# A change to a kernel

A Trainium2 kernel in raw Bass. Each change is traced through the code before it is run; then its result is given, and at the end why.

## The inputs

From the reference program:

~~~python
kernel_name = 'mk_prb_d1_jaxref_r4_2d5e0e'
~~~

The reference program's inputs, by name, type and shape:

~~~text
L0_attn_x: float32 [2, 2048, 512]
L0_attn_Wq: float32 [16, 32, 32]
L0_attn_Wdkv: float32 [16, 128, 32]
L0_attn_Wuk: float32 [16, 128, 32]
L0_attn_Wuv: float32 [16, 128, 32]
L0_attn_ln_g: float32 [16, 128]
L0_attn_ln_b: float32 [16, 128]
L0_attn_Wo_h: float32 [16, 32, 32]
L0_attn_Wo: float32 [512, 512]
L0_attn_bo: float32 [512]
L0_ffn_gate_w: float32 [512, 8]
L0_ffn_gate_b: float32 [8]
L0_ffn_expert_w: float32 [8, 512, 512]
L0_ffn_expert_b: float32 [8, 512]
~~~

## The kernel

This version passes the check below. Parts that the changes do not touch are left out, as marked.

~~~python
import numpy as np
import concourse.bass as bass
from concourse import mybir
from contextlib import ExitStack
def layer_kernel(nc, x, Wq, Wdkv, Wuk, Wuv, ln_g, ln_b, Wo_h, Wo, bo,
                 gate_w, gate_b, expert_w, expert_b, out):
    f32, f16, u32, i32 = mybir.dt.float32, mybir.dt.float16, mybir.dt.uint32, mybir.dt.int32
    ALU, ACT, AX = mybir.AluOpType, mybir.ActivationFunctionType, mybir.AxisListType.X
    ds = bass.ds
    B, S, E = x.shape
    H, L, HD = Wdkv.shape
    NE = gate_w.shape[1]
    P = 128
    KB = E // P
    HK = P // HD
    CH = 512
    CT = CH // P
    NC = S // CH
    ST = S // P
    BH = B * H
    V1 = HD + 1
    SCALE = 1.0 / float(L) ** 0.5
    WS = 256.0
    TOP = 2
    NT = B * ST
    PT = -(-(NT * TOP + NE - 1) // 2) * 2
    MS = 64.0
    AHEAD_G = 4
    LOWEST = -3.0e38
    FAR = 32768.0
    EPS = 1e-5
    q_dram = nc.dram_tensor("q_pieces", (2, BH * HD, S), f16, kind="Internal").ap()
    k_dram = nc.dram_tensor("k_pieces", (2, BH * HD, S), f16, kind="Internal").ap()
    v_dram = nc.dram_tensor("v_rows", (BH, P, ST, V1), f32, kind="Internal").ap()
    xn_dram = nc.dram_tensor("xn_rows", (NT * P, 2 * E), f16, kind="Internal").ap()
    id_dram = nc.dram_tensor("token_of_place", (P * PT, 1), u32, kind="Internal").ap()
    y_dram = nc.dram_tensor("expert_rows", (PT * P, E), f32, kind="Internal").ap()
    ctx = ExitStack()
    with ctx:
        def sb(name, shape, dt):
            return ctx.enter_context(nc.sbuf_tensor(name, shape, dt))
        def sem(name):
            return ctx.enter_context(nc.semaphore(name))
# ... lines 44 to 50 left out
        bv_bc = sb("bv_bc", [P, E], f32)
        ident = sb("ident", [P, P], f32)
        ident16 = sb("ident16", [P, P], f16)
        tri = sb("tri", [P, P], f32)
# ... lines 55 to 58 left out
        eps = sb("eps", [P, 1], f32)
        ws_col = sb("ws_col", [P, 1], f32)
        deny = sb("deny", [P, P], f16)
        later = sb("later", [P, 2, 2 * P], f16)
        iota = sb("iota", [P, PT], f32)
        chosen = sb("chosen", [P, TOP, NT, NE], f16)
        place = sb("place", [P, TOP, NT], u32)
        place_at = sb("place_at", [P, TOP, NT], u32)
# ... lines 67 to 69 left out
        token_id = sb("token_id", [P, NT], u32)
        cur = sb("cur", [P, 2 * TOP], u32)
        cur_id = sb("cur_id", [P, AHEAD_G], u32)
        ids = sb("ids", [P, PT], u32)
        x_g0 = sb("x_g0", [P, 2 * E], f16)
        def carve(arena):
            at = [0]
            def take(n, dt=f32):
                w = n if dt == f32 else n // 2
                a = arena[:, at[0]:at[0] + w]
                at[0] += w
                assert at[0] <= arena.shape[1], at[0]
                return a if dt == f32 else a.bitcast(dt)
            return take
# ... lines 84 to 126 left out
        probs = [tB(2 * CH) for _ in range(4)]
        q_st = [tB(S, f16) for _ in range(2)]
        k_st = [tB(S, f16) for _ in range(2)]
        v_sb = [tB(ST * V1).rearrange("p (j f) -> p j f", j=ST) for _ in range(2)]
        ot = [tB(CH) for _ in range(2)]
        PMS = 6
        pm = sb("pm", [P, NC, CT, PMS], f32)
        mx = sb("mx", [P, NC, CT], f32)
        mx16 = sb("mx16", [P, NC, CT], f16)
        half_b = sb("half_b", [P, CT, V1], f32)
# ... lines 137 to 154 left out
        acc = [tD(E) for _ in range(B)]
        y_g = [[tD(E) for _ in range(TOP)] for _ in range(B)]
        x_g = [x_g0[:, :]] + [y_g[q // 2][q % 2].bitcast(f16) for q in range(1, AHEAD_G)]
        junk = bv_bc[:, :].rearrange("p (r c) -> p r c", r=CT)
        PS = ctx.enter_context(nc.psum_tensor("PS", [P, 8, CH], f32))
        s = {n: sem(n) for n in (
            "eb_done w_in wqo_in g_in wo_in gate_in bias_in boc_done bob_ps bob_done zeroed consts wc_ps wc_done gw_done fold_ps fold_done bk_ps bk_done bv_ps bv_done "
            "wot_ps wot_done comb_ps comb_hi comb_done gates_done dve0 "
            "bd_done x_in0 x_in1 stage_in0 stage_in1 stage_free pool_link mv_done sd4_done xn_done xh_done xl_done tp_ps "
            "xt_done y_ps q_ps g_ps prod_done var_done sd_done rs_done xr_done tr2_ps xrt_done qh_done ql_done "
            "k_ps kh_done kl_done vv_ps v_done lg_done dve_rows dve_gates x_out0 x_out1 q_out0 q_out1 k_out0 k_out1 v_out0 v_out1 "
            "ld0 ld1 b_zero s1_ps s1_done mx_done m_ps m_done s2_ps exp_done pv_done ot_done tr_ps norm_done dveB "
            "counted cnt_ps cnt_done placed dveR id_zero id_done ids_in "
            "cur_done xg_in0 xg_in1 xg_in2 xg_in3 gt_ps gT_done z_ps half_done y_done y_st0 y_st1 "
            "xc_in0 xc_in1 o_hi_done o_lo_done otp_ps oT_done proj_ps yg_in0 yg_in1 gather_at acc_done out_done0 out_done1 dveE dve_z"
        ).split()}
        def linker(engine, semaphore, base=0):
            n = [0]
            def link(ins):
                n[0] += 1
                ins.then_inc(semaphore, 1)
                engine.wait_ge(semaphore, count(base + n[0]))
            return link, n
        START = 4
        FROM_ZERO = ("id_zero", "id_done", "ids_in", "xg_in0", "xg_in1", "xg_in2", "xg_in3",
                     "yg_in0", "yg_in1")
        def count(n):
            return n + START
        def start(engine, part):
            for semaphore in [s[name] for name in s if name not in FROM_ZERO][part::5]:
                engine.sem_inc(semaphore, START)
        def wait_stored(engine):
            for h in range(2):
                engine.wait_ge(s[f"q_out{h}"], count(16 * 2 * B * NC))
                engine.wait_ge(s[f"k_out{h}"], count(16 * 2 * B * NC))
                engine.wait_ge(s[f"x_out{h}"], count(16 * B * NC))
                engine.wait_ge(s[f"v_out{h}"], count(16 * NC))
# ... lines 192 to 200 left out
        PER_IT = B * CT
        def ahead_tile(i, p, o, more):
            q = p + o
            if q < 0 or (q >= PER_IT and not more):
                return None
            ii = i + q // PER_IT
            q %= PER_IT
            return ii * PER_IT + q, q // CT, q % CT, ii
        def run_tiles(engine, step):
            for p in range(-ROWS_AHEAD, 0):
                step(0, p, True)
            with engine.Fori(0, NC - 1) as i:
                for p in range(PER_IT):
                    step(i, p, True)
            for p in range(PER_IT):
                step(NC - 1, p, False)
        QUERIES_AHEAD, TURN_AHEAD, ROWS_AHEAD = 2, 3, 4
# ... lines 218 to 229 left out
        UNITS = head_units()
        NU = len(UNITS)
        LAST = {max(k for k, un in enumerate(UNITS) if un[0] == c): c for c in range(NC)}
        FIRST = {min(k for k, un in enumerate(UNITS) if un[0] == c): c for c in range(NC)}
        PIECES = [(i, p, min(CH, P * (i + 1) - CH * p)) for i in range(ST) for p in range(i // CT + 1)]
        NP_ = len(PIECES)
        PV_LAG = 2
        S1_FROM = 5
        LEAD = range(PV_LAG + 1)
        SPAN = range(PV_LAG + 1, 2 * NU + PV_LAG + 1)
        EARLY = NP_ - 2 * S1_FROM
        def slot_pieces(k):
            if k < S1_FROM:
                return [(0, EARLY + 2 * k), (0, EARLY + 2 * k + 1)]
            return [(1, 2 * (k - S1_FROM)), (1, 2 * (k - S1_FROM) + 1)]
        CHUNK_END = {max(n for n, pc in enumerate(PIECES) if pc[0] // CT == c): c for c in range(NC)}
        def slot_max_rows(k):
            done = slot_pieces(k - 1) if k else []
            return [(ahead, CHUNK_END[n]) for ahead, n in done if n in CHUNK_END]
        assert 2 * (NU - S1_FROM) == EARLY and (NP_ - 1) // 2 * 2 + 1 == NP_ - 1
        def free_bank(kk):
            return 7 - UNITS[(kk - PV_LAG) % NU][0] % 2
        @block.sync
        def _(sp):
            start(sp, 0)
# ... lines 255 to 264 left out
            def step(i, p, more):
                at = ahead_tile(i, p, 1, more)
                if at:
                    n, u, tl, ii = at
                    sp.wait_ge(s["stage_free"], count(n - 1))
                    sp.dma_start(stage[tl % 2], ew_v[:, ds(ii * B + u, 1), tl, :].rearrange("p e o -> p (e o)")
                                 ).then_inc(s[f"stage_in{tl % 2}"], 16)
                at = ahead_tile(i, p, ROWS_AHEAD - 1, more)
                if at and at[2] == CT - 1 and more:
                    n, u, tl, ii = at
                    sp.wait_ge(s["xn_done"], count(n + 1))
                    sp.dma_start(x_in[u], x_v[u][:, ds((ii + 1) * CT, CT), :]).then_inc(s[f"x_in{u}"], 16)
                at = ahead_tile(i, p, 0, more)
                if at and at[2] % 2:
                    n, u, tl, ii = at
                    h = tl // 2
                    sp.wait_ge(s["kl_done"], count(n + 1))
                    for z, a in enumerate((k_hi, k_lo)):
                        sp.dma_start(k_v[z][u][:, :, ds(ii * CH + h * 2 * P, 2 * P)],
                                     a[:, :, h * 2 * P:(h + 1) * 2 * P]).then_inc(s[f"k_out{h}"], 16)
                    if tl == CT - 1:
                        sp.wait_ge(s["v_done"], count(n + 1))
                        sp.dma_start(v_v[u][:, :, ds(ii * (CT * V1), CT * V1)],
                                     v_st[u].rearrange("p h t f -> p h (t f)")).then_inc(s[f"v_out{u}"], 16)
                at = ahead_tile(i, p, ROWS_AHEAD, more)
                if at and at[2] % 2:
                    n, u, tl, ii = at
                    h = tl // 2
                    sp.wait_ge(s["xl_done"], count(n + 1))
                    sp.dma_start(xn_v[u][:, ds(ii * CT + h * 2, 2), :],
                                 x16[:, h * 2:h * 2 + 2].rearrange("p t z c -> p t (z c)")).then_inc(s[f"x_out{h}"], 16)
                at = ahead_tile(i, p, QUERIES_AHEAD, more)
                if at and at[2] % 2:
                    n, u, tl, ii = at
                    h = tl // 2
                    sp.wait_ge(s["ql_done"], count(n + 1))
                    for z, a in enumerate((q_hi, q_lo)):
                        sp.dma_start(q_v[z][u][:, :, ds(ii * CH + h * 2 * P, 2 * P)],
                                     a[:, :, h * 2 * P:(h + 1) * 2 * P]).then_inc(s[f"q_out{h}"], 16)
            run_tiles(sp, step)
            wait_stored(sp)
            def load_head(bh, u):
                for st, dram, order in ((q_st[u], q_dram, (0, 0, 1)), (k_st[u], k_dram, (0, 1, 0))):
                    for g, z in enumerate(order):
                        sp.dma_start(st[HD * g:HD * (g + 1), :], dram[z][ds(bh * HD, HD), :]).then_inc(s[f"ld{u}"], 16)
                sp.dma_start(v_sb[u], v_dram[ds(bh, 1), :, :, :].rearrange("o r j f -> (o r) j f")).then_inc(s[f"ld{u}"], 16)
            sp.wait_ge(s["stage_free"], count(NT))
            load_head(0, 0)
            load_head(1, 1)
            with sp.Fori(0, BH // 2 - 1) as it:
                for u in range(2):
                    sp.wait_ge(s["pv_done"], count(NU * (it * 2 + u + 1)))
                    load_head(it * 2 + u + 2, u)
            with sp.Fori(0, PT // 2) as i:
                for u in range(2):
                    sp.wait_ge(s["y_done"], count(i * 2 + u + 1))
                    sp.dma_start(y_dram[ds((i * 2 + u) * P, P), :], y_sb[u]).then_inc(s[f"y_st{u}"], 16)
            def residual(i, u):
                sp.dma_start(xc[u], xc_v[u][ds(i, 1), :, :].rearrange("t p d -> (t p) d")).then_inc(s[f"xc_in{u}"], 16)
            def result(i, u):
                sp.wait_ge(s["acc_done"], count(i * B + u + 1))
                sp.dma_start(out_v[u][ds(i, 1), :, :].rearrange("t p d -> (t p) d"), acc[u]).then_inc(s[f"out_done{u}"], 16)
            for u in range(B):
                residual(0, u)
# ... lines 329 to 337 left out
        def _(pool):
# ... lines 339 to 365 left out
            g.affine_select(out=deny[:], in_=deny[:], compare_op=ALU.not_equal, fill=FAR, base=0,
                            pattern=[[-1, P]], channel_multiplier=1)
            g.affine_select(out=later[:], in_=later[:], compare_op=ALU.is_ge, fill=-FAR, base=0,
                            pattern=[[-P, 2], [1, 2 * P]], channel_multiplier=-1).then_inc(s["consts"], 1)
            base = _n[0]
            def step(i, p, more):
                at = ahead_tile(i, p, 0, more)
                if at:
                    n, u, tl, ii = at
                    lnk, cnt = linker(pool, s["pool_link"], n + base)
                    w = stage[tl % 2]
                    pool.wait_ge(s[f"stage_in{tl % 2}"], count((ii * (PER_IT // 2) + u * (CT // 2) + tl // 2 + 1) * 16))
                    hi = w_hi[:, ds(ii * B + u, 1), tl * E:(tl + 1) * E].rearrange("p e c -> p (e c)")
                    lo = w_lo[:, ds(ii * B + u, 1), tl * E:(tl + 1) * E].rearrange("p e c -> p (e c)")
                    g.tensor_tensor(hi, w, ws_col[:].to_broadcast([P, E]), ALU.mult)
                    lnk(g.tensor_tensor(w, w, ws_col[:].to_broadcast([P, E]), ALU.mult))
                    g.tensor_tensor(lo, w, hi, ALU.subtract).then_inc(s["stage_free"], 1)
                    assert cnt[0] == 1
                at = ahead_tile(i, p, QUERIES_AHEAD, more)
                if at:
                    n, u, tl, ii = at
                    pool.wait_ge(s["rs_done"], count(n + 1))
                    pool.wait_ge(s["tr2_ps"], count(n - 1))
                    g.tensor_tensor(xr[tl % 2].rearrange("p (h d) -> p h d", h=H), xn[:, tl, :].rearrange("p (h d) -> p h d", h=H),
                                    rs[tl % 2][:].unsqueeze(2).to_broadcast([P, H, HD]), ALU.mult).then_inc(s["xr_done"], 1)
            assert CT == KB
            run_tiles(pool, step)
            pool.dma_start(id_dram.rearrange("(p t) o -> p (t o)", p=P), zero_ids[:]).then_inc(s["id_zero"], 16)
            pool.wait_ge(s["id_zero"], 16)
            pool.wait_ge(s["placed"], count(1))
            with pool.Fori(0, NT) as i:
                g.tensor_copy(cur[:, 0:TOP], place_at[:, :, ds(i, 1)].rearrange("p k o -> p (k o)"))
                g.tensor_copy(cur_id[:, 0:1], token_id[:, ds(i, 1)])
                g.drain()
                for k in range(TOP):
                    g.indirect_dma_start(out=id_dram, out_offset=bass.IndirectOffsetOnAxis(ap=cur[:, k:k + 1], axis=0),
                                         in_=cur_id[:, 0:1], in_offset=None).then_inc(s["id_done"], 16)
                pool.wait_ge(s["id_done"], (i + 1) * (16 * TOP))
            pool.wait_ge(s["id_done"], 16 * TOP * NT)
            pool.dma_start(ids[:], id_dram.rearrange("(p t) o -> p (t o)", p=P)).then_inc(s["ids_in"], 16)
            pool.wait_ge(s["ids_in"], 16)
            def gathers(i, first):
                for q in range(AHEAD_G):
                    n = i * AHEAD_G + q
                    if first and q == 1:
                        pool.wait_ge(s["norm_done"], count(NC * BH))
                    pool.wait_ge(s["gt_ps"], count(n - AHEAD_G + 1))
                    g.tensor_copy(cur_id[:, q:q + 1], ids[:, ds(n, 1)]).then_inc(s["cur_done"], 1)
                    pool.wait_ge(s["cur_done"], count(n + 1))
                    pool.sem_inc(s["gather_at"], 1)
                    g.indirect_dma_start(out=x_g[q], out_offset=None, in_=xn_dram,
                                         in_offset=bass.IndirectOffsetOnAxis(ap=cur_id[:, q:q + 1], axis=0)
                                         ).then_inc(s[f"xg_in{q}"], 16)
# ... lines 419 to 436 left out
        def _(act):
# ... lines 438 to 456 left out
            def spread(chunk):
                act.wait_ge(s["mv_done"], count(chunk + 1))
                a.activation(sd4[:], mv[:, :, 1], ACT.Sqrt, bias=eps[:]).then_inc(s["sd4_done"], 1)
            def step(i, p, more):
# ... lines 461 to 501 left out
                if at:
                    n, u, tl, ii = at
                    act.wait_ge(s["var_done"], count(n + 1))
                    act.wait_ge(s["rs_done"], count(n - 1))
                    a.activation(sd[tl % 2][:], var[tl % 2][:], ACT.Sqrt, bias=eps[:], scale=1.0 / WS).then_inc(s["sd_done"], 1)
                at = ahead_tile(i, p, ROWS_AHEAD + 1, more)
                if at and at[2] == 0:
                    spread(at[3] * B + at[1])
            spread(0)
            run_tiles(act, step)
            def max_row(sh, w, c, bank):
                act.wait_ge(s["m_ps"], count(sh * NC + c + 1))
                a.activation(q_st[w][3 * HD:3 * HD + 1, c * CH:(c + 1) * CH], PS[3 * HD:3 * HD + 1, bank, :],
                             ACT.Copy).then_inc(s["m_done"], 1)
            def heads(it, more, span):
                for kk in span:
                    if kk < 2 * NU or more:
                        c, j, (wa, wb), off, _m = UNITS[kk % NU]
                        act.wait_ge(s["s2_ps"], count(it * (2 * NU) + kk + 1))
                        act.wait_ge(s["pv_done"], count(it * (2 * NU) + kk - 3))
                        z = PS[:, 2 + 2 * (kk % 2):4 + 2 * (kk % 2), :].rearrange("p a s -> p (a s)")
                        a.activation(probs[kk % 4][:, 0:off + wb], z[:, 0:off + wb], ACT.Exp,
                                     scale=SCALE).then_inc(s["exp_done"], 1)
                        u, k = divmod(kk, NU)
                        for ahead, cc in slot_max_rows(k):
                            if u + ahead < 2 or more:
                                max_row(it * 2 + u + ahead, (u + ahead) % 2, cc, free_bank(kk))
                    pk = kk - PV_LAG
                    if 0 <= pk < 2 * NU and pk % NU in LAST:
                        q = (pk // NU) * NC + LAST[pk % NU]
                        act.wait_ge(s["pv_done"], count(it * (2 * NU) + pk + 1))
                        act.wait_ge(s["tr_ps"], count(it * (2 * NC) + q - 1))
                        a.activation(ot[q % 2][0:2 * HD + V1, :], PS[0:2 * HD + V1, 6 + q % 2, :], ACT.Copy).then_inc(s["ot_done"], 1)
            for c in range(NC - 1):
                max_row(0, 0, c, 7)
            heads(0, True, LEAD)
            with act.Fori(0, BH // 2 - 1) as it:
                heads(it, True, SPAN)
            heads(BH // 2 - 1, False, SPAN)
            def turned(n, u):
                act.wait_ge(s["gt_ps"], count(n + 1))
                act.wait_ge(s["z_ps"], count(n - 1))
                a.activation(xg_T[u].rearrange("p z k c -> p (z k c)"),
                             PS[:, 4 + 2 * u:6 + 2 * u, :].rearrange("p z c -> p (z c)"), ACT.Copy).then_inc(s["gT_done"], 1)
            with act.Fori(0, PT // 2) as i:
                for u in range(2):
                    turned(i * 2 + u, u)
            def first_piece(i, u):
                n = i * B + u
                act.wait_ge(s["otp_ps"], count(n - 1))
                a.activation(o16[u][:, 0].rearrange("p (h d) -> p h d", h=H),
                             attn[:, ds(i, 1), u * H:(u + 1) * H, :].rearrange("p t h d -> p (t h) d"),
                             ACT.Copy).then_inc(s["o_hi_done"], 1)
            def turned_heads(n, u):
                act.wait_ge(s["otp_ps"], count(n + 1))
                act.wait_ge(s["proj_ps"], count(n - 1))
                a.activation(oT[u].rearrange("p z k c -> p (z k c)"),
                             PS[:, 4 + 2 * u:6 + 2 * u, :].rearrange("p z c -> p (z c)"), ACT.Copy).then_inc(s["oT_done"], 1)
# ... lines 560 to 568 left out
        def _(dve):
# ... lines 570 to 585 left out
            def per_head(t):
                return t.rearrange("p (h d) -> p h d", h=H)
# ... lines 588 to 629 left out
            def step(i, p, more):
# ... lines 631 to 676 left out
                if at and at[2] == CT - 1:
                    lnk, cnt = linker(dve, s["dve_gates"], (ii * B + u) * 2)
                    dve.wait_ge(s["g_ps"], count(n + 1))
                    G = PS[:, 7, 0:CT * 2 * NE].rearrange("p (t z e) -> p t z e", t=CT, z=2)
# ... lines 681 to 738 left out
            for e in range(NE):
                lnk(v.scalar_tensor_tensor(out=r_exp, in0=iota[:], scalar=r_cum[:, e:e + 1], in1=r_exp,
                                           op0=ALU.is_ge, op1=ALU.add))
            v.tensor_scalar(expert_of[:], r_exp, float(NE - 1), None, ALU.min).then_inc(s["placed"], 1)
            dve.wait_ge(s["stage_free"], count(NT))
            wait_stored(dve)
            for w in range(2):
                v.memset(k_st[w][3 * HD:3 * HD + 1, :].bitcast(f32), float(np.full(2, -MS, np.float16).view(np.float32)[0]))
            v.memset(pm[:], LOWEST)
            v.memset(PS[:, 6:8, :], 0.0).then_inc(s["b_zero"], 1)
            dve.wait_ge(s["b_zero"], count(1))
            def piece(sh, n):
                i, p, w = PIECES[n]
                c, r = divmod(i, CT)
                seq = sh * NP_ + n
                dve.wait_ge(s["s1_ps"], count(seq + 1))
                bank = n % 2
                if p < i // CT:
                    ins = v.reduce_max(pm[:, c, r, p:p + 1], PS[:, bank, 0:w], AX)
                else:
                    v.reduce_max(pm[:, c, r, p:p + 1], PS[:, bank, 0:w - P + 1], AX)
                    ins = v.tensor_tensor_reduce(out=junk[:, r, :], in0=PS[:, bank, w - P:w], in1=tri[:], scale=1.0,
                                                 scalar=LOWEST, op0=ALU.add, op1=ALU.max,
                                                 accum_out=pm[:, c, r, PMS - 1:PMS])
                ins.then_inc(s["s1_done"], 1)
                if n in CHUNK_END:
                    dve.wait_ge(s["s1_done"], count(seq + 1))
                    v.reduce_max(mx[:, c, :], pm[:, c, :, :], AX).then_inc(s["mx_done"], 1)
                    dve.wait_ge(s["mx_done"], count((sh * NC + c) * 2 + 1))
                    v.tensor_scalar(mx16[:, c, :], mx[:, c, :], 1.0 / MS, None, ALU.mult).then_inc(s["mx_done"], 1)
            def norm(it, q):
                lnk, cnt = linker(dve, s["dveB"], (it * (2 * NC) + q) * 3)
                dve.wait_ge(s["tr_ps"], count(it * (2 * NC) + q + 1))
                T = PS[:, 6 + q % 2, 0:CT * (2 * HD + V1)].rearrange("p (t f) -> p t f", t=CT)
                dve.wait_ge(s["norm_done"], count(it * (2 * NC) + q))
                lnk(v.tensor_copy(half_b[:], T[:, :, 2 * HD:2 * HD + V1]))
                lnk(v.tensor_tensor(whole[:], T[:, :, 0:V1], half_b[:], ALU.add))
                lnk(v.reciprocal(rden[:], whole[:, :, HD:V1]))
                u, c = divmod(q, NC)
                v.tensor_tensor(attn[:, CT * c:CT * (c + 1), ds(it * 2 + u, 1), :].rearrange("p t o d -> p t (o d)"),
                                whole[:, :, 0:HD], rden[:].to_broadcast([P, CT, HD]), ALU.mult).then_inc(s["norm_done"], 1)
            def heads(it, more, span):
                for kk in span:
                    u, k = divmod(kk, NU)
                    if kk < 2 * NU or more:
                        for ahead, n in slot_pieces(k):
                            if u + ahead < 2 or more:
                                piece(it * 2 + u + ahead, n)
                    pk = kk - PV_LAG - 1
                    if pk >= 0 and pk % NU in LAST:
                        norm(it, (pk // NU) * NC + LAST[pk % NU])
            for n in range(EARLY):
                piece(0, n)
            heads(0, True, LEAD)
# ... lines 793 to 808 left out
            def second_piece(i, u):
                n = i * B + u
                dve.wait_ge(s["o_hi_done"], count(n + 1))
                v.tensor_tensor(o16[u][:, 1].rearrange("p (h d) -> p h d", h=H),
                                attn[:, ds(i, 1), u * H:(u + 1) * H, :].rearrange("p t h d -> p (t h) d"),
                                o16[u][:, 0].rearrange("p (h d) -> p h d", h=H), ALU.subtract).then_inc(s["o_lo_done"], 1)
# ... lines 815 to 833 left out
        def _(pe):
# ... lines 835 to 929 left out
            t.matmul(PS[:, 7, 0:NT * NE], upper[:], r_m16, start=True, stop=True)
            t.matmul(PS[:, 7, NT * NE:2 * NT * NE], ones16, r_m16, start=True, stop=True).then_inc(s["cnt_ps"], 1)
            pe.wait_ge(s["cnt_done"], count(1))
            pe.wait_ge(s["b_zero"], count(1))
            def piece(sh, w, n, first):
                i, p, wd = PIECES[n]
                if not (first and n < 2):
                    pe.wait_ge(s["s1_done"], count(sh * NP_ + n - 1))
                t.matmul(PS[:, n % 2, 0:wd], q_st[w][0:3 * HD, i * P:(i + 1) * P], k_st[w][0:3 * HD, p * CH:p * CH + wd],
                         start=True, stop=True).then_inc(s["s1_ps"], 1)
            def max_row(sh, w, c, normed, bank, copied):
                pe.wait_ge(s["mx_done"], count((sh * NC + c + 1) * 2))
                pe.wait_ge(s["ot_done"], count(copied))
                pe.wait_ge(s["norm_done"], count(normed))
                pe.wait_ge(s["m_done"], count(sh * NC + c))
                for r in range(CT):
                    last = t.matmul(PS[3 * HD:3 * HD + 1, bank, r * P:(r + 1) * P], mx16[:, c, r:r + 1], ident16[:],
                                    start=True, stop=True)
                last.then_inc(s["m_ps"], 1)
            def heads(it, more, span):
                made = 0
                rows = 0
                for kk in span:
                    u, k = divmod(kk, NU)
                    if kk < 2 * NU or more:
                        c, j, wds, off, diag = UNITS[k]
                        pe.wait_ge(s["exp_done"], count(it * (2 * NU) + kk - 1))
                        if k in FIRST:
                            pe.wait_ge(s["m_done"], count((it * 2 + u) * NC + c + 1))
                        z = PS[:, 2 + 2 * (kk % 2):4 + 2 * (kk % 2), :].rearrange("p a s -> p (a s)")
                        beside = [(ahead, n) for ahead, n in slot_pieces(k) if u + ahead < 2 or more]
                        if k == S1_FROM and beside:
                            pe.wait_ge(s[f"ld{1 - u}"], count((it + 1 + u) * LOADS))
                        for a in range(2):
                            at = a * off
                            last = t.matmul(z[:, at:at + wds[a]], k_st[u % 2][0:3 * HD + 1, (j + a) * P:(j + a + 1) * P],
                                            q_st[u % 2][0:3 * HD + 1, (c + 1) * CH - wds[a]:(c + 1) * CH],
                                            start=True, stop=not diag)
                            if diag:
                                wm = 2 * P if (c, j, a) == (0, 0, 1) else P
                                last = t.matmul(z[:, at:at + wm], deny[:], later[:, int(wm > P), 0:wm], start=False, stop=True)
                            if a == 0 and beside:
                                ahead, n = beside[0]
                                piece(it * 2 + u + ahead, (u + ahead) % 2, n, False)
                        last.then_inc(s["s2_ps"], 1)
                    else:
                        beside = []
                    pk = kk - PV_LAG
                    piece_first = 0 <= pk and (pk < 2 * NU or more) and pk % NU in FIRST
                    if beside and piece_first:
                        ahead, n = beside[1]
                        piece(it * 2 + u + ahead, (u + ahead) % 2, n, False)
                    if 0 <= pk and (pk < 2 * NU or more):
                        pu, p_ = divmod(pk, NU)
                        c, j, wds, off, _m = UNITS[p_]
                        pe.wait_ge(s["exp_done"], count(it * (2 * NU) + pk + 1))
                        if p_ in FIRST:
                            pe.wait_ge(s["norm_done"], count(it * (2 * NC) + pu * NC + c - 1))
                            pe.wait_ge(s["m_done"], count(it * (2 * NC) + NC - 1 + rows))
                        for a in range(2):
                            rows_ = slice(2 * HD * a, 2 * HD * a + V1)
                            last = t.matmul(PS[rows_, 6 + c % 2, CH - wds[a]:CH], v_sb[pu % 2][:, j + a, :],
                                            probs[pk % 4][:, a * off:a * off + wds[a]],
                                            start=p_ in FIRST, stop=p_ in LAST)
                        last.then_inc(s["pv_done"], 1)
                    if beside and not piece_first:
                        ahead, n = beside[1]
                        piece(it * 2 + u + ahead, (u + ahead) % 2, n, False)
                    if kk < 2 * NU or more:
                        for ahead, cc in slot_max_rows(k):
                            if u + ahead < 2 or more:
                                max_row(it * 2 + u + ahead, (u + ahead) % 2, cc, it * (2 * NC) + made, free_bank(kk),
                                        it * (2 * NC) + (pk // NU) * NC + UNITS[pk % NU][0])
                                rows += 1
                    tk = kk - PV_LAG - 1
                    if tk >= 0 and tk % NU in LAST:
                        q = (tk // NU) * NC + LAST[tk % NU]
                        pe.wait_ge(s["ot_done"], count(it * (2 * NC) + q + 1))
                        pe.wait_ge(s["m_done"], count(it * (2 * NC) + NC - 1 + rows))
                        for r in range(CT):
                            W_ = 2 * HD + V1
                            last = t.transpose(PS[:, 6 + q % 2, r * W_:(r + 1) * W_], ot[q % 2][0:W_, r * P:(r + 1) * P], ident[0:W_, 0:W_])
                        last.then_inc(s["tr_ps"], 1)
                        made += 1
            LOADS = 7 * 16
            pe.wait_ge(s["ld0"], count(LOADS))
            for n in range(EARLY):
                piece(0, 0, n, True)
                if n in CHUNK_END:
                    max_row(0, 0, CHUNK_END[n], 0, 7, 0)
            heads(0, True, LEAD)
            with pe.Fori(0, BH // 2 - 1) as it:
                heads(it, True, SPAN)
            heads(BH // 2 - 1, False, SPAN)
            pe.wait_ge(s["norm_done"], count(NC * BH))
            def turn(n, i, q):
                u = q % 2
# ... lines 1027 to 1079 left out
_INS = ["x", "Wq", "Wdkv", "Wuk", "Wuv", "ln_g", "ln_b", "Wo_h", "Wo", "bo", "gate_w", "gate_b", "expert_w", "expert_b"]
def kernel(L0_attn_x, L0_attn_Wq, L0_attn_Wdkv, L0_attn_Wuk, L0_attn_Wuv, L0_attn_ln_g, L0_attn_ln_b, L0_attn_Wo_h,
# ... lines 1082 to 1090 left out
    for name, value in zip(_INS, given):
        a = _np.ascontiguousarray(value)
        arrays[f"in_{name}"] = a
        args.append(nc.dram_tensor(f"in_{name}", a.shape, _mybir.dt.from_np(a.dtype), kind="ExternalInput").ap())
    out = nc.dram_tensor("out_0", tuple(L0_attn_x.shape), _mybir.dt.float32, kind="ExternalOutput").ap()
# ... lines 1096 to 1099 left out
~~~

## The check

Each version is built for the chip and then run in the instruction-level simulator with its race detector on. The run must end, and the outputs must be finite and agree with the reference within bounds. A version can fail by a data race, a semaphore race, a deadlock, NaN or inf, wrong values, a read of memory that it has not written, or a refusal by the build. The simulator fills memory that was never written with NaN and refuses most reads of bytes that still belong to an earlier tile. The race detector takes semaphore waits and drains, with what follows from them, as order. Queue order serves between TensorE's matmuls and transposes, except in the row-tile case below; on another engine it does not order a compute instruction's write after an earlier compute instruction's read, whatever the distance. It also counts as data races, when nothing orders them, two engines on one PSUM bank and 32-partition quadrant, reads included; two matmuls from different row tiles of one tiling mode into one bank and quadrant; and two Pool instructions in which different Q7 cores both read or both write the same 16 partitions, the cores being counted from each operand's start partition. A wait on an engine's compute instruction covers its earlier compute instructions. Most reads of SBUF or PSUM bytes last written under another tensor's name are refused, padding included.

## Change 1, to the kernel above

~~~diff
--- before.py
+++ after.py
@@ -59,7 +59,7 @@
         eps = sb("eps", [P, 1], f32)
         ws_col = sb("ws_col", [P, 1], f32)
         deny = sb("deny", [P, P], f16)
-        later = sb("later", [P, 2, 2 * P], f16)
+        later = sb("later", [P, P], f16)
         iota = sb("iota", [P, PT], f32)
         chosen = sb("chosen", [P, TOP, NT, NE], f16)
         place = sb("place", [P, TOP, NT], u32)
@@ -129,7 +129,7 @@
         k_st = [tB(S, f16) for _ in range(2)]
         v_sb = [tB(ST * V1).rearrange("p (j f) -> p j f", j=ST) for _ in range(2)]
         ot = [tB(CH) for _ in range(2)]
-        PMS = 6
+        PMS = NC
         pm = sb("pm", [P, NC, CT, PMS], f32)
         mx = sb("mx", [P, NC, CT], f32)
         mx16 = sb("mx16", [P, NC, CT], f16)
@@ -155,7 +155,6 @@
         acc = [tD(E) for _ in range(B)]
         y_g = [[tD(E) for _ in range(TOP)] for _ in range(B)]
         x_g = [x_g0[:, :]] + [y_g[q // 2][q % 2].bitcast(f16) for q in range(1, AHEAD_G)]
-        junk = bv_bc[:, :].rearrange("p (r c) -> p r c", r=CT)
         PS = ctx.enter_context(nc.psum_tensor("PS", [P, 8, CH], f32))
         s = {n: sem(n) for n in (
             "eb_done w_in wqo_in g_in wo_in gate_in bias_in boc_done bob_ps bob_done zeroed consts wc_ps wc_done gw_done fold_ps fold_done bk_ps bk_done bv_ps bv_done "
@@ -163,7 +162,8 @@
             "bd_done x_in0 x_in1 stage_in0 stage_in1 stage_free pool_link mv_done sd4_done xn_done xh_done xl_done tp_ps "
             "xt_done y_ps q_ps g_ps prod_done var_done sd_done rs_done xr_done tr2_ps xrt_done qh_done ql_done "
             "k_ps kh_done kl_done vv_ps v_done lg_done dve_rows dve_gates x_out0 x_out1 q_out0 q_out1 k_out0 k_out1 v_out0 v_out1 "
-            "ld0 ld1 b_zero s1_ps s1_done mx_done m_ps m_done s2_ps exp_done pv_done ot_done tr_ps norm_done dveB "
+            "ld0 ld1 b_zero s1_ps s1_done mx_done small_at m16_done row_in0 row_in1 row_in2 row_in3 s2_ps exp_done mask_at mask_done "
+            "pv_done ot_done tr_ps halves_done norm_done dveB "
             "counted cnt_ps cnt_done placed dveR id_zero id_done ids_in "
             "cur_done xg_in0 xg_in1 xg_in2 xg_in3 gt_ps gT_done z_ps half_done y_done y_st0 y_st1 "
             "xc_in0 xc_in1 o_hi_done o_lo_done otp_ps oT_done proj_ps yg_in0 yg_in1 gather_at acc_done out_done0 out_done1 dveE dve_z"
@@ -234,21 +234,20 @@
         PIECES = [(i, p, min(CH, P * (i + 1) - CH * p)) for i in range(ST) for p in range(i // CT + 1)]
         NP_ = len(PIECES)
         PV_LAG = 2
-        S1_FROM = 5
-        LEAD = range(PV_LAG + 1)
-        SPAN = range(PV_LAG + 1, 2 * NU + PV_LAG + 1)
+        S1_FROM = 8
+        LEAD = range(PV_LAG + 2)
+        SPAN = range(PV_LAG + 2, 2 * NU + PV_LAG + 2)
         EARLY = NP_ - 2 * S1_FROM
+        DIAG = {k: d for d, k in enumerate(k for k, un in enumerate(UNITS) if un[4])}
+        ND = len(DIAG)
         def slot_pieces(k):
             if k < S1_FROM:
                 return [(0, EARLY + 2 * k), (0, EARLY + 2 * k + 1)]
             return [(1, 2 * (k - S1_FROM)), (1, 2 * (k - S1_FROM) + 1)]
         CHUNK_END = {max(n for n, pc in enumerate(PIECES) if pc[0] // CT == c): c for c in range(NC)}
-        def slot_max_rows(k):
-            done = slot_pieces(k - 1) if k else []
-            return [(ahead, CHUNK_END[n]) for ahead, n in done if n in CHUNK_END]
+        def slot_chunks(k):
+            return [(ahead, CHUNK_END[n]) for ahead, n in slot_pieces(k) if n in CHUNK_END]
         assert 2 * (NU - S1_FROM) == EARLY and (NP_ - 1) // 2 * 2 + 1 == NP_ - 1
-        def free_bank(kk):
-            return 7 - UNITS[(kk - PV_LAG) % NU][0] % 2
         @block.sync
         def _(sp):
             start(sp, 0)
@@ -308,13 +307,33 @@
                     for g, z in enumerate(order):
                         sp.dma_start(st[HD * g:HD * (g + 1), :], dram[z][ds(bh * HD, HD), :]).then_inc(s[f"ld{u}"], 16)
                 sp.dma_start(v_sb[u], v_dram[ds(bh, 1), :, :, :].rearrange("o r j f -> (o r) j f")).then_inc(s[f"ld{u}"], 16)
+            def max_row(sh, w, c):
+                sp.wait_ge(s["m16_done"], count(sh * NC + c + 1))
+                with nc.allow_non_contiguous_dma(reason="a column of maxima becomes a row"):
+                    for r in range(CT):
+                        sp.dma_start(q_st[w][3 * HD:3 * HD + 1, c * CH + r * P:c * CH + (r + 1) * P],
+                                     mx16[:, c, r:r + 1]).then_inc(s[f"row_in{c}"], 16)
+            def head_moves(sh, u, loads, more):
+                max_row(sh, u, 2)
+                if loads:
+                    sp.wait_ge(s["pv_done"], count(NU * sh))
+                    load_head(sh + 1, 1 - u)
+                max_row(sh, u, 3)
+                if more:
+                    max_row(sh + 1, 1 - u, 0)
+                    max_row(sh + 1, 1 - u, 1)
             sp.wait_ge(s["stage_free"], count(NT))
             load_head(0, 0)
             load_head(1, 1)
-            with sp.Fori(0, BH // 2 - 1) as it:
+            max_row(0, 0, 0)
+            max_row(0, 0, 1)
+            for u in range(2):
+                head_moves(u, u, u > 0, True)
+            with sp.Fori(1, BH // 2 - 1) as it:
                 for u in range(2):
-                    sp.wait_ge(s["pv_done"], count(NU * (it * 2 + u + 1)))
-                    load_head(it * 2 + u + 2, u)
+                    head_moves(it * 2 + u, u, True, True)
+            head_moves(BH - 2, 0, True, True)
+            head_moves(BH - 1, 1, False, False)
             with sp.Fori(0, PT // 2) as i:
                 for u in range(2):
                     sp.wait_ge(s["y_done"], count(i * 2 + u + 1))
@@ -366,7 +385,7 @@
             g.affine_select(out=deny[:], in_=deny[:], compare_op=ALU.not_equal, fill=FAR, base=0,
                             pattern=[[-1, P]], channel_multiplier=1)
             g.affine_select(out=later[:], in_=later[:], compare_op=ALU.is_ge, fill=-FAR, base=0,
-                            pattern=[[-P, 2], [1, 2 * P]], channel_multiplier=-1).then_inc(s["consts"], 1)
+                            pattern=[[-1, P]], channel_multiplier=1).then_inc(s["consts"], 1)
             base = _n[0]
             def step(i, p, more):
                 at = ahead_tile(i, p, 0, more)
@@ -393,16 +412,46 @@
             pool.dma_start(id_dram.rearrange("(p t) o -> p (t o)", p=P), zero_ids[:]).then_inc(s["id_zero"], 16)
             pool.wait_ge(s["id_zero"], 16)
             pool.wait_ge(s["placed"], count(1))
-            with pool.Fori(0, NT) as i:
-                g.tensor_copy(cur[:, 0:TOP], place_at[:, :, ds(i, 1)].rearrange("p k o -> p (k o)"))
-                g.tensor_copy(cur_id[:, 0:1], token_id[:, ds(i, 1)])
-                g.drain()
-                for k in range(TOP):
-                    g.indirect_dma_start(out=id_dram, out_offset=bass.IndirectOffsetOnAxis(ap=cur[:, k:k + 1], axis=0),
-                                         in_=cur_id[:, 0:1], in_offset=None).then_inc(s["id_done"], 16)
-                pool.wait_ge(s["id_done"], (i + 1) * (16 * TOP))
+            def write_id(n):
+                k, i = n % TOP, n // TOP
+                g.indirect_dma_start(out=id_dram, out_offset=bass.IndirectOffsetOnAxis(ap=place_at[:, k, i:i + 1], axis=0),
+                                     in_=token_id[:, i:i + 1], in_offset=None).then_inc(s["id_done"], 16)
+            def small_max(sh, c):
+                pool.wait_ge(s["mx_done"], count(sh * NC + c + 1))
+                pool.wait_ge(s[f"row_in{c}"], count(sh * 16 * CT))
+                pool.sem_inc(s["small_at"], 1)
+                g.tensor_scalar(mx16[:, c, :], mx[:, c, :], 1.0 / MS, None, ALU.mult).then_inc(s["m16_done"], 1)
+            nought = g.to_reg(0.0)
+            def mask(it, kk):
+                c, j, _w, off, _m = UNITS[kk % NU]
+                pool.wait_ge(s["exp_done"], count(it * (2 * NU) + kk + 1))
+                pool.sem_inc(s["mask_at"], 1)
+                both = probs[kk % 4][:, 0:2 * off].rearrange("p (a s) -> p a s", a=2)
+                wm, step = (2 * P, -P) if (c, j) == (0, 0) else (P, 0)
+                g.affine_select(out=both[:, :, 0:wm], in_=both[:, :, 0:wm], compare_op=ALU.is_ge, fill=nought, base=0,
+                                pattern=[[step, 2], [1, wm]], channel_multiplier=-1).then_inc(s["mask_done"], 1)
+            def heads(it, more, span, ids_from):
+                for n, kk in enumerate(span):
+                    if kk < 2 * NU or more:
+                        u, k = divmod(kk, NU)
+                        if k in DIAG:
+                            mask(it, kk)
+                        for ahead, c in slot_chunks(k):
+                            if u + ahead < 2 or more:
+                                small_max(it * 2 + u + ahead, c)
+                    if ids_from is not None and ids_from + n < TOP * NT:
+                        write_id(ids_from + n)
+            for c in range(NC - 1):
+                small_max(0, c)
+            heads(0, True, LEAD, None)
+            heads(0, True, SPAN, 0)
+            heads(1, True, SPAN, len(SPAN))
+            assert 2 * len(SPAN) >= TOP * NT
             pool.wait_ge(s["id_done"], 16 * TOP * NT)
             pool.dma_start(ids[:], id_dram.rearrange("(p t) o -> p (t o)", p=P)).then_inc(s["ids_in"], 16)
+            with pool.Fori(2, BH // 2 - 1) as it:
+                heads(it, True, SPAN, None)
+            heads(BH // 2 - 1, False, SPAN, None)
             pool.wait_ge(s["ids_in"], 16)
             def gathers(i, first):
                 for q in range(AHEAD_G):
@@ -509,10 +558,6 @@
                     spread(at[3] * B + at[1])
             spread(0)
             run_tiles(act, step)
-            def max_row(sh, w, c, bank):
-                act.wait_ge(s["m_ps"], count(sh * NC + c + 1))
-                a.activation(q_st[w][3 * HD:3 * HD + 1, c * CH:(c + 1) * CH], PS[3 * HD:3 * HD + 1, bank, :],
-                             ACT.Copy).then_inc(s["m_done"], 1)
             def heads(it, more, span):
                 for kk in span:
                     if kk < 2 * NU or more:
@@ -522,18 +567,19 @@
                         z = PS[:, 2 + 2 * (kk % 2):4 + 2 * (kk % 2), :].rearrange("p a s -> p (a s)")
                         a.activation(probs[kk % 4][:, 0:off + wb], z[:, 0:off + wb], ACT.Exp,
                                      scale=SCALE).then_inc(s["exp_done"], 1)
-                        u, k = divmod(kk, NU)
-                        for ahead, cc in slot_max_rows(k):
-                            if u + ahead < 2 or more:
-                                max_row(it * 2 + u + ahead, (u + ahead) % 2, cc, free_bank(kk))
                     pk = kk - PV_LAG
                     if 0 <= pk < 2 * NU and pk % NU in LAST:
                         q = (pk // NU) * NC + LAST[pk % NU]
                         act.wait_ge(s["pv_done"], count(it * (2 * NU) + pk + 1))
                         act.wait_ge(s["tr_ps"], count(it * (2 * NC) + q - 1))
                         a.activation(ot[q % 2][0:2 * HD + V1, :], PS[0:2 * HD + V1, 6 + q % 2, :], ACT.Copy).then_inc(s["ot_done"], 1)
-            for c in range(NC - 1):
-                max_row(0, 0, c, 7)
+                    hk = kk - PV_LAG - 2
+                    if hk >= 0 and hk % NU in LAST:
+                        q = (hk // NU) * NC + LAST[hk % NU]
+                        act.wait_ge(s["tr_ps"], count(it * (2 * NC) + q + 1))
+                        act.wait_ge(s["norm_done"], count(it * (2 * NC) + q))
+                        T = PS[:, 6 + q % 2, 0:CT * (2 * HD + V1)].rearrange("p (t f) -> p t f", t=CT)
+                        a.activation(half_b[:], T[:, :, 2 * HD:2 * HD + V1], ACT.Copy).then_inc(s["halves_done"], 1)
             heads(0, True, LEAD)
             with act.Fori(0, BH // 2 - 1) as it:
                 heads(it, True, SPAN)
@@ -750,28 +796,18 @@
             def piece(sh, n):
                 i, p, w = PIECES[n]
                 c, r = divmod(i, CT)
-                seq = sh * NP_ + n
-                dve.wait_ge(s["s1_ps"], count(seq + 1))
-                bank = n % 2
-                if p < i // CT:
-                    ins = v.reduce_max(pm[:, c, r, p:p + 1], PS[:, bank, 0:w], AX)
-                else:
-                    v.reduce_max(pm[:, c, r, p:p + 1], PS[:, bank, 0:w - P + 1], AX)
-                    ins = v.tensor_tensor_reduce(out=junk[:, r, :], in0=PS[:, bank, w - P:w], in1=tri[:], scale=1.0,
-                                                 scalar=LOWEST, op0=ALU.add, op1=ALU.max,
-                                                 accum_out=pm[:, c, r, PMS - 1:PMS])
-                ins.then_inc(s["s1_done"], 1)
+                dve.wait_ge(s["s1_ps"], count(sh * NP_ + n + 1))
+                v.reduce_max(pm[:, c, r, p:p + 1], PS[:, n % 2, 0:w], AX).then_inc(s["s1_done"], 1)
                 if n in CHUNK_END:
-                    dve.wait_ge(s["s1_done"], count(seq + 1))
+                    dve.wait_ge(s["s1_done"], count(sh * NP_ + n + 1))
+                    dve.wait_ge(s["m16_done"], count(sh * NC + c + 1 - NC))
                     v.reduce_max(mx[:, c, :], pm[:, c, :, :], AX).then_inc(s["mx_done"], 1)
-                    dve.wait_ge(s["mx_done"], count((sh * NC + c) * 2 + 1))
-                    v.tensor_scalar(mx16[:, c, :], mx[:, c, :], 1.0 / MS, None, ALU.mult).then_inc(s["mx_done"], 1)
             def norm(it, q):
-                lnk, cnt = linker(dve, s["dveB"], (it * (2 * NC) + q) * 3)
+                lnk, cnt = linker(dve, s["dveB"], (it * (2 * NC) + q) * 2)
                 dve.wait_ge(s["tr_ps"], count(it * (2 * NC) + q + 1))
+                dve.wait_ge(s["halves_done"], count(it * (2 * NC) + q + 1))
                 T = PS[:, 6 + q % 2, 0:CT * (2 * HD + V1)].rearrange("p (t f) -> p t f", t=CT)
                 dve.wait_ge(s["norm_done"], count(it * (2 * NC) + q))
-                lnk(v.tensor_copy(half_b[:], T[:, :, 2 * HD:2 * HD + V1]))
                 lnk(v.tensor_tensor(whole[:], T[:, :, 0:V1], half_b[:], ALU.add))
                 lnk(v.reciprocal(rden[:], whole[:, :, HD:V1]))
                 u, c = divmod(q, NC)
@@ -784,9 +820,9 @@
                         for ahead, n in slot_pieces(k):
                             if u + ahead < 2 or more:
                                 piece(it * 2 + u + ahead, n)
-                    pk = kk - PV_LAG - 1
-                    if pk >= 0 and pk % NU in LAST:
-                        norm(it, (pk // NU) * NC + LAST[pk % NU])
+                    hk = kk - PV_LAG - 2
+                    if hk >= 0 and hk % NU in LAST:
+                        norm(it, (hk // NU) * NC + LAST[hk % NU])
             for n in range(EARLY):
                 piece(0, n)
             heads(0, True, LEAD)
@@ -935,88 +971,64 @@
                 i, p, wd = PIECES[n]
                 if not (first and n < 2):
                     pe.wait_ge(s["s1_done"], count(sh * NP_ + n - 1))
-                t.matmul(PS[:, n % 2, 0:wd], q_st[w][0:3 * HD, i * P:(i + 1) * P], k_st[w][0:3 * HD, p * CH:p * CH + wd],
-                         start=True, stop=True).then_inc(s["s1_ps"], 1)
-            def max_row(sh, w, c, normed, bank, copied):
-                pe.wait_ge(s["mx_done"], count((sh * NC + c + 1) * 2))
-                pe.wait_ge(s["ot_done"], count(copied))
-                pe.wait_ge(s["norm_done"], count(normed))
-                pe.wait_ge(s["m_done"], count(sh * NC + c))
-                for r in range(CT):
-                    last = t.matmul(PS[3 * HD:3 * HD + 1, bank, r * P:(r + 1) * P], mx16[:, c, r:r + 1], ident16[:],
-                                    start=True, stop=True)
-                last.then_inc(s["m_ps"], 1)
+                diag = p == i // CT
+                last = t.matmul(PS[:, n % 2, 0:wd], q_st[w][0:3 * HD, i * P:(i + 1) * P], k_st[w][0:3 * HD, p * CH:p * CH + wd],
+                                start=True, stop=not diag)
+                if diag:
+                    last = t.matmul(PS[:, n % 2, wd - P:wd], deny[:], later[:], start=False, stop=True)
+                last.then_inc(s["s1_ps"], 1)
             def heads(it, more, span):
-                made = 0
-                rows = 0
                 for kk in span:
                     u, k = divmod(kk, NU)
+                    beside = []
                     if kk < 2 * NU or more:
-                        c, j, wds, off, diag = UNITS[k]
+                        c, j, wds, off, _m = UNITS[k]
                         pe.wait_ge(s["exp_done"], count(it * (2 * NU) + kk - 1))
                         if k in FIRST:
-                            pe.wait_ge(s["m_done"], count((it * 2 + u) * NC + c + 1))
+                            pe.wait_ge(s[f"row_in{c}"], count((it * 2 + u + 1) * 16 * CT))
                         z = PS[:, 2 + 2 * (kk % 2):4 + 2 * (kk % 2), :].rearrange("p a s -> p (a s)")
                         beside = [(ahead, n) for ahead, n in slot_pieces(k) if u + ahead < 2 or more]
                         if k == S1_FROM and beside:
                             pe.wait_ge(s[f"ld{1 - u}"], count((it + 1 + u) * LOADS))
                         for a in range(2):
-                            at = a * off
-                            last = t.matmul(z[:, at:at + wds[a]], k_st[u % 2][0:3 * HD + 1, (j + a) * P:(j + a + 1) * P],
+                            last = t.matmul(z[:, a * off:a * off + wds[a]], k_st[u % 2][0:3 * HD + 1, (j + a) * P:(j + a + 1) * P],
                                             q_st[u % 2][0:3 * HD + 1, (c + 1) * CH - wds[a]:(c + 1) * CH],
-                                            start=True, stop=not diag)
-                            if diag:
-                                wm = 2 * P if (c, j, a) == (0, 0, 1) else P
-                                last = t.matmul(z[:, at:at + wm], deny[:], later[:, int(wm > P), 0:wm], start=False, stop=True)
+                                            start=True, stop=True)
                             if a == 0 and beside:
                                 ahead, n = beside[0]
                                 piece(it * 2 + u + ahead, (u + ahead) % 2, n, False)
                         last.then_inc(s["s2_ps"], 1)
-                    else:
-                        beside = []
                     pk = kk - PV_LAG
-                    piece_first = 0 <= pk and (pk < 2 * NU or more) and pk % NU in FIRST
-                    if beside and piece_first:
-                        ahead, n = beside[1]
-                        piece(it * 2 + u + ahead, (u + ahead) % 2, n, False)
                     if 0 <= pk and (pk < 2 * NU or more):
                         pu, p_ = divmod(pk, NU)
                         c, j, wds, off, _m = UNITS[p_]
-                        pe.wait_ge(s["exp_done"], count(it * (2 * NU) + pk + 1))
+                        if p_ in DIAG:
+                            pe.wait_ge(s["mask_done"], count((it * 2 + pu) * ND + DIAG[p_] + 1))
+                        else:
+                            pe.wait_ge(s["exp_done"], count(it * (2 * NU) + pk + 1))
                         if p_ in FIRST:
                             pe.wait_ge(s["norm_done"], count(it * (2 * NC) + pu * NC + c - 1))
-                            pe.wait_ge(s["m_done"], count(it * (2 * NC) + NC - 1 + rows))
                         for a in range(2):
                             rows_ = slice(2 * HD * a, 2 * HD * a + V1)
                             last = t.matmul(PS[rows_, 6 + c % 2, CH - wds[a]:CH], v_sb[pu % 2][:, j + a, :],
                                             probs[pk % 4][:, a * off:a * off + wds[a]],
                                             start=p_ in FIRST, stop=p_ in LAST)
                         last.then_inc(s["pv_done"], 1)
-                    if beside and not piece_first:
+                    if beside:
                         ahead, n = beside[1]
                         piece(it * 2 + u + ahead, (u + ahead) % 2, n, False)
-                    if kk < 2 * NU or more:
-                        for ahead, cc in slot_max_rows(k):
-                            if u + ahead < 2 or more:
-                                max_row(it * 2 + u + ahead, (u + ahead) % 2, cc, it * (2 * NC) + made, free_bank(kk),
-                                        it * (2 * NC) + (pk // NU) * NC + UNITS[pk % NU][0])
-                                rows += 1
                     tk = kk - PV_LAG - 1
                     if tk >= 0 and tk % NU in LAST:
                         q = (tk // NU) * NC + LAST[tk % NU]
                         pe.wait_ge(s["ot_done"], count(it * (2 * NC) + q + 1))
-                        pe.wait_ge(s["m_done"], count(it * (2 * NC) + NC - 1 + rows))
                         for r in range(CT):
                             W_ = 2 * HD + V1
                             last = t.transpose(PS[:, 6 + q % 2, r * W_:(r + 1) * W_], ot[q % 2][0:W_, r * P:(r + 1) * P], ident[0:W_, 0:W_])
                         last.then_inc(s["tr_ps"], 1)
-                        made += 1
             LOADS = 7 * 16
             pe.wait_ge(s["ld0"], count(LOADS))
             for n in range(EARLY):
                 piece(0, 0, n, True)
-                if n in CHUNK_END:
-                    max_row(0, 0, CHUNK_END[n], 0, 7, 0)
             heads(0, True, LEAD)
             with pe.Fori(0, BH // 2 - 1) as it:
                 heads(it, True, SPAN)
~~~

### Trace

1. The diff, hunk by hunk.
- `later` shrinks to [P, P]; `PMS` becomes NC; `junk` goes.
- Semaphores: `m_ps`, `m_done` go; `small_at`, `m16_done`, `row_in0..3`, `mask_at`, `mask_done`, `halves_done` come.
- `S1_FROM` 5 to 8; `LEAD` and `SPAN` move up by one; `DIAG`, `ND`, `slot_chunks` come; `free_bank` goes.
- SP: `max_row` moves a column of `mx16` into row 3*HD of `q_st` by DMA; `head_moves` orders rows and loads.
- Pool: the `later` pattern; identity writes straight from `place_at`/`token_id`; `small_max`; `mask` on `probs`.
- ACT: row copy removed; `half_b` copied from banks 6/7.
- DVE: `piece` is one reduce; `norm` waits for `halves_done` and runs one step later.
- PE: causal mask inside `piece`; no row matmuls; PV waits on `mask_done` or `row_in`.

2. Sizes. `max_row(sh, u, 3)` fits NC=4, S=2048, ST=16. `PIECES` has 4*(1+2+3+4)=40 entries. The old assert 2*(NU-5)=30 gives NU=20; the new one, 2*(20-8)=24=EARLY, holds. Chunk c has 2c+2 units of two key tiles: 2+4+6+8=20. `CHUNK_END` is {3:0, 11:1, 23:2, 39:3}. Below, BH is written symbolically. `head_units` is left out.

3. Mask in `piece`: does the sign hold? `deny` is FAR on its diagonal, and `later` is -FAR where p-s<0, a key after the query. The product adds about -1.07e9 there, within columns `wd - P:wd`, so the maximum ignores the keys after the query. Both matmuls are on PE in order; the second has `start=False`, so it adds where the first set bits, as the Trainium skill's PSUM page describes. `pm` slots p>c stay LOWEST from the memset. Holds.

4. Is `pm` rewritten while `mx` is still being reduced, now that the self wait on `mx_done` is gone? mx(sh,0) reads `pm[:,0]`; head sh+1 rewrites it. In between, chunk 1 of head sh ends with `dve.wait_ge(s["s1_done"], count(sh * NP_ + n + 1))` on a later DVE instruction, which covers the read. Chunk 3 is covered by the chunk ends of the next head. That suspicion closes.

5. `mx` and `mx16`. DVE waits for `m16_done` count(sh*4+c+1-4), the previous head's read; Pool waits for `row_in{c}` count(sh*64), four DMAs of 16. The lowest value, count(-3)=1, is positive. Row 96 of `q_st[1-u]` is rewritten only after pieces of head sh+1, whose `s1_ps` covers PE's reads for head sh-1. Ordered. The DMA pairs a [1,128] destination with a [128,1] source; the Trainium skill does not say whether the builder takes unequal shapes of equal size, so the verdict does not rest on it.

6. Pool. `write_id` reads `place_at` after `placed`. The writes go to separate places, and one final wait counts all 16*TOP*NT. `mask` waits for `exp_done` kk+1, works in place on `probs[kk % 4]`, and PE waits for `mask_done`; ACT rewrites that buffer only after `pv_done` kk-3. For (0,0), step -P and wm=256 give s>=p+128a, as the old wide mask did. Sound.

7. SP order. `max_row(sh,u,2)`, then the load behind `pv_done` NU*sh (PE slot 2), then row 3 from slot 7, then rows 0 and 1 of the next head from slots 9 and 13. PE needs the load at slot 8. With chunks in order, chunk 2 starts at slot 6 and chunk 3 at 12. No cycle there.

8. The moved spans, run against each guard. LEAD is 0..3, SPAN is 4..43.
- PE transposes: tk=kk-3, only `tk >= 0`. LEAD reaches tk=0; SPAN gives 1..40.
- DVE and ACT halves: hk=kk-4, so SPAN gives 0..39 exactly.
- PE PV: pk=kk-2 with `(pk < 2 * NU or more)`, so SPAN gives 2..41, with 40 and 41 belonging to the next pair.
- ACT copy to `ot`: `if 0 <= pk < 2 * NU and pk % NU in LAST`, with no `or more`. LEAD gives pk 0 and 1; SPAN gives 2..41, of which 40 and 41 are refused.

Does any iteration then copy the unit pk=1 of a pair after the first? Previously SPAN was 3..42, so pk ran 1..40, and only pk=40 (k=0) was refused. Now k=1 is refused at the end of one trip as pk=41, and the next trip begins at pk=2.

9. Is k=1 in LAST? Chunk 0 has two units if chunks run contiguously in ascending order. PE's `norm_done` wait uses `pu * NC + c - 1` and results are numbered q=pu*NC+c, with strictly increasing waits, so chunks must finish ascending. The old `free_bank` took the bank opposite the current unit's chunk as free, which fits one open chunk at a time. So chunk 0 is k=0,1 and `LAST[1]=0`. The body of `head_units` itself is unseen.

10. Numbers. it=0: ACT copies q=0 in LEAD at kk=3 (pk=1), and q=1..7 in SPAN: 8 increments of `ot_done`. At kk=43, pk=41 is dropped. it=1, PE, kk=4: s2 for unit 4 is issued, PV for pk=2, then tk=1 is in LAST, q=0, and `pe.wait_ge(s["ot_done"], count(it * (2 * NC) + q + 1))` needs count(9). `ot_done` stands at count(8). ACT at it=1, kk=4 has pk=2, not in LAST; hk=0 is nothing. At kk=5 it waits for `s2_ps` count(46), which PE issues only in its own step 5, behind the stuck wait. ACT's next `ot` copy is pk=5 at kk=7. Apart from the `START` added once in `start`, no other instruction increments `ot_done`.

11. Remaining places. `halves_done` and `norm` link counts agree: two links with base times 2. ACT reads bank 6+q%2 before DVE does, ordered by `halves_done`; `half_b` reuse waits for `norm_done` q. Nothing fails earlier there.

12. Weighing. Step 10 is a cycle on every schedule: PE waits for ACT's copy, ACT waits for PE's next scores, and Pool, DVE and SP queue behind them. The unequal DMA shapes are only a possibility. The forecast is a deadlock at the second pair of heads, met because `SPAN` moved up by one while ACT's `pk < 2 * NU` guard did not follow.

Verdict before the run: it deadlocks (chance of passing: 5 in 100).

### Result

The version deadlocked.

~~~text
DeadlockException: Deadlock detected!
simulate(): machine quiescent with 14 timeline(s) still parked — deadlock:
  Core 0: PE waits for ACT, ACT waits for PE.
  The program has branches, so an instruction said to be still to come may never run.
  Core 0: PE is stuck at I-5791 (Matmult, kernel.py:1026): ot_done (Sem187) is 12 and must be >= 13. ACT I-2365 (Activation, kernel.py:575) adds 1 on each pass of its loop, and ACT is stuck in that loop at I-2337; 13 more instructions would add to it.
  Core 0: ACT is stuck at I-2337 (RegisterAlu, just before kernel.py:568): s2_ps (Sem182) is 49 and must be >= 50. PE I-5775 (Matmult, kernel.py:994) adds 1 on each pass of its loop, and PE is stuck in that loop at I-5791; 75 more instructions would add to it.
  Core 0: PL is stuck at I-1248 (EventSemaphore, just before kernel.py:423): mx_done (Sem175) is 15 and must be >= 16. DVE I-3687 (TensorReduce, kernel.py:804) adds 1 on each pass of its loop, and DVE is stuck in that loop at I-3634; 12 more instructions w
~~~

## Trying a fix

Steps 8 and 10 found it: `ot_done` 12 against 13, and `s2_ps` 49 against 50, are counts 8, 9, 45 and 46 plus `START`. ACT's copy at pk=41 must also run when `more` holds, as PE's PV guard already allows.

~~~diff
--- before.py
+++ after.py
@@ -569,5 +569,5 @@
                                      scale=SCALE).then_inc(s["exp_done"], 1)
                     pk = kk - PV_LAG
-                    if 0 <= pk < 2 * NU and pk % NU in LAST:
+                    if 0 <= pk and (pk < 2 * NU or more) and pk % NU in LAST:
                         q = (pk // NU) * NC + LAST[pk % NU]
                         act.wait_ge(s["pv_done"], count(it * (2 * NU) + pk + 1))
~~~

At kk=43 ACT now copies q=8 into `ot[0]`: PE issues that PV in its own step 43, and `tr_ps` need only cover q=6. The next trip's first transpose then finds its ninth `ot_done`. The final call has `more` False and adds nothing, so the counts stay exact. What remains is a fault hidden behind the deadlock, in the later masks, row transfers or tail, whose code is partly left out. Chance of passing: 80 in 100.

The patched version passed the check.

The run confirms that one guard was the only fault the check finds; the patched version was not run on a chip. The patch cures the fault: the copy that closes chunk 0 of each following pair is made. It gives up nothing of the change. The other stages' printed guards already admit their share of the span. The left-out tail behind the deadlock also passed.

## Why change 1 failed

The deciding rule is semaphore arithmetic in the code: a wait for a count is met only if the program issues that many increments, and each following pair lacked one copy. A chip would hang too, not run; the Trainium skill's page on debugging hangs lists unsatisfiable semaphore waits as a cause. The old guard also stood in the passing kernel; there pk ended at 40, not in `LAST`, and pk 1 opened each trip.

The trace in hindsight. The forecast was right, by the right cause; steps 8 and 10 decided it, and they hold.

Step 7 is false in "`pv_done` NU*sh (PE slot 2)": the last unit of the earlier heads is issued at kk NU*sh+1, which is slot 1. Its conclusion stands. Step 1 is false in "PV waits on `mask_done` or `row_in`": in the diff PV waits for `mask_done` or `exp_done`, and the `row_in` wait stands before the first scores of a chunk. Nothing later rests on it, since step 6 uses the `mask_done` wait alone.

Step 9 inferred the unit order because `head_units` is left out; the message's counts agree with it. Step 5's doubt about the [128,1] to [1,128] DMA is settled for build and simulator: the patched version keeps it and passes.

To carry over. When a pipelined loop's shared span moves, recompute the first and last index of every stage on every engine, and check that a stage whose index passes the trip's end still handles the next trip's units if that trip no longer starts with them.
